# A change to a kernel

A Trainium2 kernel in raw Bass. Each change is traced through the code before it is run; then its result is given, and at the end why.

## The inputs

From the reference program:

~~~python
kernel_name = 'mk_decoder_postln_d4_seqx_r4_1b52d3'
~~~

The reference program's inputs, by name, type and shape:

~~~text
x: float32 [16, 128, 256]
ctx_1024: float32 [16, 128, 256]
mask_BxSxS2_if1: int32 [16, 128, 128]
L0_attn_W_u: float32 [256, 256]
L0_attn_b_u: float32 [256]
L0_attn_W_g: float32 [256, 256]
L0_attn_b_g: float32 [256]
L0_attn_A: float32 [256, 256]
L0_attn_Bm: float32 [256, 256]
L0_attn_Cm: float32 [256, 256]
L0_attn_D: float32 [256]
L0_xattn_tab_g: float32 [256]
L0_xattn_tab_b: float32 [256]
L0_xattn_vid_g: float32 [256]
L0_xattn_vid_b: float32 [256]
L0_xattn_Wq: float32 [256, 768]
L0_xattn_Wk: float32 [256, 768]
L0_xattn_Wv: float32 [256, 768]
L0_xattn_q_g: float32 [768]
L0_xattn_q_b: float32 [768]
L0_xattn_k_g: float32 [768]
L0_xattn_k_b: float32 [768]
L0_xattn_Wo: float32 [768, 256]
L0_xattn_bo: float32 [256]
L0_ffn_w_gate: float32 [1024, 256]
L0_ffn_w_up: float32 [1024, 256]
L0_ffn_w_down: float32 [256, 1024]
L1_attn_w_in: float32 [1024, 256]
L1_attn_b_in: float32 [1024]
L1_attn_w_conv: float32 [512, 1, 4]
L1_attn_b_conv: float32 [512]
L1_attn_w_x: float32 [784, 512]
L1_attn_b_x: float32 [784]
L1_attn_w_out: float32 [256, 512]
L1_attn_b_out: float32 [256]
L1_xattn_Wq: float32 [256, 256]
L1_xattn_bq: float32 [256]
L1_xattn_Wk: float32 [256, 256]
L1_xattn_bk: float32 [256]
L1_xattn_Wv: float32 [256, 256]
L1_xattn_bv: float32 [256]
L1_xattn_Wo: float32 [256, 256]
L1_xattn_bo: float32 [256]
L1_ffn_w_router: float32 [256, 8]
L1_ffn_w_up: float32 [7, 256, 1024]
L1_ffn_w_gate: float32 [7, 256, 1024]
L1_ffn_w_down: float32 [7, 1024, 256]
L1_ffn_ws_up: float32 [256, 1024]
L1_ffn_ws_gate: float32 [256, 1024]
L1_ffn_ws_down: float32 [1024, 256]
L2_attn_Wq: float32 [1024, 256]
L2_attn_Wk: float32 [128, 256]
L2_attn_Wv: float32 [128, 256]
L2_attn_Wo: float32 [256, 1024]
L2_xattn_w_q: float32 [256, 256]
L2_xattn_w_k: float32 [256, 256]
L2_xattn_w_v: float32 [256, 256]
L2_xattn_w_o: float32 [256, 256]
L2_xattn_b_o: float32 [256]
L2_ffn_Ws: float32 [256, 8]
L2_ffn_bs: float32 [8]
L2_ffn_W1: float32 [8, 256, 1024]
L2_ffn_b1: float32 [8, 1024]
L2_ffn_W2: float32 [8, 1024, 256]
L2_ffn_b2: float32 [8, 256]
L3_attn_Wq: float32 [256, 256]
L3_attn_bq: float32 [256]
L3_attn_Wk: float32 [256, 256]
L3_attn_bk: float32 [256]
L3_attn_Wv: float32 [256, 256]
L3_attn_bv: float32 [256]
L3_attn_Wg: float32 [256, 1]
L3_attn_bg: float32 [1]
L3_xattn_Wq: float32 [256, 256]
L3_xattn_Wk: float32 [256, 256]
L3_xattn_Wv: float32 [256, 256]
L3_xattn_Wo: float32 [256, 256]
L3_xattn_bo: float32 [256]
L3_ffn_gate_w: float32 [8, 256]
L3_ffn_expert_bias: float32 [8]
L3_ffn_w_up: float32 [8, 1024, 256]
L3_ffn_w_down: float32 [8, 256, 1024]
~~~

## The kernel

This version passes the check below. Parts that the changes do not touch are left out, as marked.

~~~python
import math
from contextlib import ExitStack
import numpy as np
import concourse.bass as bass
from concourse import mybir
ALU = mybir.AluOpType
ACT = mybir.ActivationFunctionType
AX = mybir.AxisListType
F32 = mybir.dt.float32
BF16 = mybir.dt.bfloat16
I32 = mybir.dt.int32
U32 = mybir.dt.uint32
P = 128
NB = 16
D = 256
KD = D // P
G = 4
NG = NB // G
GT = G * P
LN_EPS = 1e-5
MASKED = -3.0e38
SLOTS = 256
TILE_MAX = 24
ONE_CHOICE_TILES = (NB * P + 7 * (SLOTS - 1)) // SLOTS
class Core:
    def __init__(self, nc, ctx):
        self.nc = nc
        self.spent = []
        self.X = ctx.enter_context(nc.sbuf_tensor("X", [P, NB, D], F32))
        self.XT = ctx.enter_context(nc.sbuf_tensor("XT", [P, KD, NB * P], F32))
        self.CT = ctx.enter_context(nc.sbuf_tensor("CT", [P, KD, NB * P], F32))
        self.ident = ctx.enter_context(nc.sbuf_tensor("ident", [P, P], F32))
        self.identb = ctx.enter_context(nc.sbuf_tensor("ident_bf16", [P, P], BF16))
        self.ones = ctx.enter_context(nc.sbuf_tensor("ones", [P, P], F32))
# ... lines 35 to 38 left out
        self.zeros = ctx.enter_context(nc.sbuf_tensor("zeros", [P, 2 * D], F32))
        self.mhalf = ctx.enter_context(nc.sbuf_tensor("mhalf", [P, 1], F32))
def hold(eng, core):
    eng.sem_inc(core.held, 1)
class Stage:
    def __init__(self, core, name):
        self.core, self.nc, self.name = core, core.nc, name
# ... lines 46 to 52 left out
        core = self.core
# ... lines 54 to 59 left out
    def sb(self, name, shape, dt=F32):
        return self.ctx.enter_context(self.nc.sbuf_tensor(f"{self.name}_{name}", shape, dt))
    def ps(self, name, shape, dt=F32):
        return self.ctx.enter_context(self.nc.psum_tensor(f"{self.name}_{name}", shape, dt))
    def sem(self, name, primed=0):
        s = self.nc.alloc_semaphore(f"{self.name}_{name}")
        self.sems.append(s)
        if primed:
            self.primed.append((s, primed))
        return s
    def prime(self, eng):
        for s, n in self.primed:
            eng.sem_inc(s, n)
    def block(self):
        return self.ctx.enter_context(self.nc.Block())
# ... lines 75 to 80 left out
class Steps:
    def __init__(self, eng, sem, per):
        self.eng, self.sem, self.per = eng, sem, per
    def turn(self, b):
        self.b, self.k = b, 0
# ... lines 86 to 90 left out
    def end(self):
        assert self.k == self.per, f"{self.k} steps, {self.per} counted"
class Tail:
    def __init__(self, s, core, T):
        self.s, self.core, self.T = s, core, T
        self.xres = s.sb("xres", [P, D])
        self.r = s.sb("r", [P, D])
        self.stats = s.sb("stats", [P, 6])
        self.mv = s.sb("mv", [P, 2])
        self.ve = s.sb("ve", [P, 1])
        self.rstd = s.sb("rstd", [P, 1])
        self.xn = s.sb("xn", [P, D])
        self.y_ready = s.sem("y_ready")
        self.y_used = s.sem("y_used", 1)
        self.xres_ready = s.sem("xres_ready")
        self.ve_ready = s.sem("ve_ready")
        self.rstd_ready = s.sem("rstd_ready")
        self.xn_ready = s.sem("xn_ready", 1)
        self.x_stored = s.sem("x_stored", 1)
        self.xT_ready = s.sem("xT_ready", 1)
        self.xT_stored = s.sem("xT_stored", 1)
        self.STEPS = 3
    def pool_residual(self, pool, b, bias=None):
# ... lines 114 to 119 left out
    def pool(self, pool, b):
        pool.wait_ge(self.ve_ready, b + 1)
        pool.tensor_tensor(self.rstd[:], self.ve[:], self.core.mhalf[:], ALU.pow).then_inc(self.rstd_ready, 1)
        pool.wait_ge(self.xn_ready, b + 2)
        hold(pool, self.core)
        pool.tensor_copy(self.core.X[:, b, :], self.xn[:]).then_inc(self.x_stored, 1)
    def vector(self, dve, steps, b, y, scale=None):
# ... lines 127 to 136 left out
    def norm(self, dve, steps, b):
        steps.then(dve.bn_stats(self.stats[:], self.r[:]))
        dve.sem_inc(self.y_used, 1)
        steps.then(dve.bn_aggr(self.mv[:], self.stats[:]))
        dve.tensor_scalar(self.ve[:], self.mv[:, 1:2], LN_EPS, None, ALU.add).then_inc(self.ve_ready, 1)
        dve.wait_ge(self.xT_ready, b + 1)
        dve.wait_ge(self.x_stored, b + 1)
        dve.wait_ge(self.rstd_ready, b + 1)
        dve.tensor_scalar(self.xn[:], self.r[:], self.mv[:, 0:1], self.rstd[:], ALU.subtract,
                          ALU.mult).then_inc(self.xn_ready, 1)
    def tensor(self, pe, b):
        pe.wait_ge(self.xn_ready, b + 2)
        pe.wait_ge(self.xT_stored, b + 1)
        pe.transpose(self.T[:, 0, :], self.xn[:, 0:P], self.core.ident[:])
        pe.transpose(self.T[:, 1, :], self.xn[:, P:D], self.core.ident[:]).then_inc(self.xT_ready, 1)
    def scalar(self, act, b):
        act.wait_ge(self.xT_ready, b + 2)
        hold(act, self.core)
        act.copy(self.core.XT[:, :, bass.ts(b, P)], self.T[:]).then_inc(self.xT_stored, 1)
class GroupTail:
    def __init__(self, s, core, T):
        self.core, self.T = core, T
        self.xres, self.r, self.xn = (s.sb(n, [P, G, D]) for n in ("xres", "r", "xn"))
        self.stats, self.mv = s.sb("stats", [P, G, 6]), s.sb("mv", [P, G, 2])
        self.ve, self.rstd = s.sb("ve", [P, G]), s.sb("rstd", [P, G])
        self.y_ready = s.sem("y_ready")
        self.y_used = s.sem("y_used", 1)
        self.xres_ready = s.sem("xres_ready")
        self.ve_ready = s.sem("ve_ready")
        self.rstd_ready = s.sem("rstd_ready")
        self.xn_ready = s.sem("xn_ready", 1)
        self.x_stored = s.sem("x_stored", 1)
        self.xT_ready = s.sem("xT_ready", 1)
        self.xT_stored = s.sem("xT_stored", 1)
        self.STEPS = 3
    def pool_residual(self, pool, g, bias):
        pool.wait_ge(self.y_used, g + 1)
        hold(pool, self.core)
        pool.tensor_tensor(self.xres[:], self.core.X[:, bass.ts(g, G), :], bias.unsqueeze(1).to_broadcast([P, G, D]),
                           ALU.add).then_inc(self.xres_ready, 1)
    def pool(self, pool, g):
        pool.wait_ge(self.ve_ready, g + 1)
        pool.tensor_tensor(self.rstd[:], self.ve[:], self.core.mhalf[:].to_broadcast([P, G]),
                           ALU.pow).then_inc(self.rstd_ready, 1)
        pool.wait_ge(self.xn_ready, g + 2)
        hold(pool, self.core)
        pool.tensor_copy(self.core.X[:, bass.ts(g, G), :], self.xn[:]).then_inc(self.x_stored, 1)
    def vector(self, dve, steps, g, y, scale=None):
        dve.wait_ge(self.xn_ready, g + 1)
        dve.wait_ge(self.xres_ready, g + 1)
        dve.wait_ge(self.y_ready, g + 1)
        if scale is None:
            steps.then(dve.tensor_tensor(self.r[:], y, self.xres[:], ALU.add))
        else:
            steps.then(dve.scalar_tensor_tensor(out=self.r[:], in0=y, scalar=scale, in1=self.xres[:],
                                                op0=ALU.mult, op1=ALU.add))
        for q in range(G):
            ins = dve.bn_stats(self.stats[:, q, :], self.r[:, q, :])
        steps.then(ins)
        dve.sem_inc(self.y_used, 1)
        for q in range(G):
            ins = dve.bn_aggr(self.mv[:, q, :], self.stats[:, q, :])
        steps.then(ins)
        dve.tensor_scalar(self.ve[:].unsqueeze(2), self.mv[:, :, 1:2], LN_EPS, None, ALU.add).then_inc(self.ve_ready, 1)
        dve.wait_ge(self.xT_ready, g + 1)
        dve.wait_ge(self.x_stored, g + 1)
        dve.wait_ge(self.rstd_ready, g + 1)
        for q in range(G):
            ins = dve.tensor_scalar(self.xn[:, q, :], self.r[:, q, :], self.mv[:, q, 0:1], self.rstd[:, q:q + 1],
                                    ALU.subtract, ALU.mult)
        ins.then_inc(self.xn_ready, 1)
    def tensor(self, pe, g):
        pe.wait_ge(self.xn_ready, g + 2)
        pe.wait_ge(self.xT_stored, g + 1)
        for k in range(KD):
            for q in range(G):
                ins = pe.transpose(self.T[:, k, bass.ts(q, P)], self.xn[:, q, bass.ts(k, P)], self.core.ident[:])
        ins.then_inc(self.xT_ready, 1)
    def scalar(self, act, g):
# ... lines 216 to 240 stand in the diff
def clear_slots(sp, core):
    for slots in (core.XS, core.YS):
        n = slots.shape[0] // SLOTS
        sp.dma_start(slots.rearrange("(t p h) d -> p t (h d)", p=P, h=2),
                     core.zeros[:].unsqueeze(1).to_broadcast([P, n, 2 * D])).then_inc(core.dram_zeroed, 16)
def store(core, out):
    with Stage(core, "store") as s:
        stored = s.sem("stored")
        block = s.block()
        @block.sync
        def _(sp):
            sp.dma_start(out.rearrange("b t d -> t b d"), core.X[:]).then_inc(stored, 16)
            sp.wait_ge(stored, 16)
def l0_attn(core, a):
    J = 16
    NC = P // J
    Q = NB * NC
    with ExitStack() as keep:
        UB = keep.enter_context(core.nc.sbuf_tensor("scan_in", [P, KD, J, Q], F32))
        S = keep.enter_context(core.nc.sbuf_tensor("scan_state", [P, KD, J, Q], F32))
        l0_attn_inputs(core, a, UB, J, NC)
        l0_attn_scan(core, a, UB, S, J, NC, Q)
        l0_attn_out(core, a, S, NC)
def l0_attn_inputs(core, a, UB, J, NC):
# ... lines 265 to 335 stand in the diff
        power = [s.sb(f"power{j}", [P, KD, D]) for j in range(1, J + 1)]
        first = s.sb("first", [P, KD, NB, NC])
        ps = [[s.ps(f"ps{i}{m}", [P, 512]) for m in range(KD)] for i in range(2)]
        pq = [s.ps(f"pq{i}", [P, KD, D]) for i in range(2)]
        pf = [s.ps(f"pf{i}", [P, KD, D]) for i in range(2)]
        loaded = s.sem("loaded")
        zeroed = s.sem("zeroed")
        step_mm = s.sem("step_mm")
# ... lines 344 to 347 left out
        block = s.block()
        @block.sync
        def _(sp):
            sp.dma_start(power[0][:], a["L0_attn_AT"].rearrange("(k p) n -> p k n", p=P)).then_inc(loaded, 16)
            sp.dma_start(A[:], a["L0_attn_A"].rearrange("(k p) n -> p k n", p=P)).then_inc(loaded, 16)
            sp.wait_ge(loaded, 32)
        @block.scalar
        def _(act):
            for j in range(1, J):
                act.wait_ge(power_mm, j)
                act.copy(power[j][:], pq[j % 2][:]).then_inc(power_stored, 1)
        @block.tensor
        def _(pe):
# ... lines 361 to 380 left out
            pe.wait_ge(power_stored, J - 1)
# ... lines 382 to 388 left out
            pe.wait_ge(carried, NC - 1)
# ... lines 390 to 399 left out
        def _(dve):
            dve.memset(first[:], 0.0).then_inc(zeroed, 1)
            for m in range(KD):
                dve.tensor_copy(S[:, m, 0, :], UB[:, m, 0, :]).then_inc(stepped, 1)
            for j in range(1, J):
                for m in range(KD):
                    dve.wait_ge(step_mm, KD * (j - 1) + m + 1)
                    dve.tensor_tensor(S[:, m, j, :], ps[j % 2][m][:, 0:Q], UB[:, m, j, :], ALU.add).then_inc(stepped, 1)
            last = S[:, :, J - 1, :].rearrange("p k (b c) -> p k b c", c=NC)
            dve.wait_ge(stepped, KD * J)
            dve.wait_ge(zeroed, 1)
            dve.tensor_copy(first[:, :, :, 1], last[:, :, :, 0]).then_inc(carried, 1)
            for c in range(2, NC):
                dve.wait_ge(carry_mm, c - 1)
                dve.tensor_tensor(first[:, :, :, c], ps[0][0][:, 0:KD * NB].rearrange("p (k b) -> p k b", k=KD),
                                  last[:, :, :, c - 1], ALU.add).then_inc(carried, 1)
            for j in range(J):
                dve.wait_ge(fix_mm, j + 1)
                dve.tensor_tensor(S[:, :, j, :], pf[j % 2][:, :, 0:Q], S[:, :, j, :], ALU.add).then_inc(fixed, 1)
def l0_attn_out(core, a, S, NC):
# ... lines 420 to 431 stand in the diff
            sp.dma_start(Cm[:], a["L0_attn_CmT"].rearrange("(k p) n -> p k n", p=P)).then_inc(loaded, 16)
            sp.dma_start(Dt[:], a["L0_attn_D"].partition_broadcast(P)).then_inc(loaded, 16)
# ... lines 434 to 476 stand in the diff
    KI = INNER // P
    HALF = INNER // 2
    THIRD = KI // 2
    VX = DHX + 1
    LAST = NB - 1
    with Stage(core, "x0") as s:
        SCALE = float(DHX) ** -0.5
# ... lines 484 to 506 left out
        xres, r, xn = (s.sb(n, [P, D]) for n in ("xres", "r", "xn"))
# ... lines 508 to 515 left out
        loaded, cleared = s.sem("loaded"), s.sem("cleared")
        xs_ready, xm_ready, xv_ready, xr_ready = (s.sem(f"x_{n}") for n in ("stats", "moments", "var", "rstd"))
# ... lines 518 to 520 left out
        ws_ready, wm_ready, wv_ready, wr_ready = (s.sem(f"w_{n}") for n in ("stats", "moments", "var", "rstd"))
# ... lines 522 to 534 left out
        y_ready, r_ready, xres_ready = s.sem("y_ready"), s.sem("r_ready"), s.sem("xres_ready")
        rs_ready, rm_ready, rv_ready, rr_ready = (s.sem(f"r_{n}") for n in ("stats", "moments", "var", "rstd"))
        xn_ready, x_stored = s.sem("xn_ready"), s.sem("x_stored")
        xT_ready, xT_stored = s.sem("xT_ready"), s.sem("xT_stored")
        block = s.block()
# ... lines 540 to 564 left out
        def _(pool):
# ... lines 566 to 593 left out
            def residual(b, first=False):
                if not first:
                    pool.wait_ge(r_ready, b)
                hold(pool, core)
                pool.tensor_tensor(xres[:], core.X[:, b, :], bot[:], ALU.add).then_inc(xres_ready, 1)
            def root(b):
                pool.wait_ge(rv_ready, b + 1)
                pool.tensor_tensor(rr[:], ver[:], core.mhalf[:], ALU.pow).then_inc(rr_ready, 1)
            def store(b):
                pool.wait_ge(xn_ready, b + 1)
                hold(pool, core)
                pool.tensor_copy(core.X[:, b, :], xn[:]).then_inc(x_stored, 1)
# ... lines 606 to 630 left out
        def _(pe):
# ... lines 632 to 639 left out
            def project(w, src, t):
                for n in range(2):
                    for k in range(KD):
                        ins = pe.matmul(pB[:, n, 0:HALF], xlT[t][:, src + k, :], w[:, k, bass.ts(n, HALF)],
                                        start=(k == 0), stop=(k == KD - 1))
                return ins
# ... lines 646 to 681 left out
            def output(b):
                pe.wait_ge(oT_stored, b + 1)
                for k in range(KI):
                    ins = pe.matmul(y, oT[:, k, :], wo[:, k, :], start=(k == 0), stop=(k == KI - 1))
                ins.then_inc(y_ready, 1)
            def turn_back(b):
                pe.wait_ge(xn_ready, b + 1)
                for k in range(KD):
                    ins = pe.transpose(pX[:, k, :], xn[:, bass.ts(k, P)], core.ident[:])
                ins.then_inc(xT_ready, 1)
# ... lines 692 to 755 left out
        def _(act):
            act.wait_ge(loaded, LOADED)
            act.wait_ge(cleared, CLEARED)
            def inputs(b, t):
                act.wait_ge(xlT_ready, b + 1)
                for k in range(2 * KD):
                    ins = act.activation(xlT[t][:, k, :], pI[:, k, :], ACT.Identity,
                                         bias=bin_[:, k:k + 1], scale=gin[:, k:k + 1])
                ins.then_inc(xlT_stored, 1)
            def query(b):
                act.wait_ge(qT_ready, b + 1)
                for k in range(KI):
                    ins = act.activation(qT[:, k, :], pT[:, k // THIRD, bass.ts(k % THIRD, P)], ACT.Identity,
                                         bias=bqk[:, 0, k:k + 1], scale=gqk[:, 0, k:k + 1])
# ... lines 770 to 783 left out
            def turn_back(b):
                act.wait_ge(xT_ready, b + 1)
                hold(act, core)
                act.copy(core.XT[:, :, bass.ts(b, P)], pX).then_inc(xT_stored, 1)
# ... lines 788 to 810 left out
        def _(dve):
# ... lines 812 to 866 left out
            def residual(b):
# ... lines 868 to 877 left out
            def scaled(b, first=False):
                dve.wait_ge(rr_ready, b + 1)
                if not first:
                    dve.wait_ge(xT_ready, b)
                    dve.wait_ge(x_stored, b)
                dve.tensor_scalar(xn[:], r[:], mvr[:, 0:1], rr[:], ALU.subtract, ALU.mult).then_inc(xn_ready, 1)
# ... lines 884 to 926 left out
    steps.then(dve.scalar_tensor_tensor(out=out, in0=w, scalar=high, in1=below, op0=ALU.is_gt, op1=ALU.subtract))
def l0_ffn(core, a):
    F = 1024
    KF = F // P
    with ExitStack() as keep:
        wgb, wub, wdb = (keep.enter_context(core.nc.sbuf_tensor(n, [P, KD * F], BF16)) for n in ("wgb", "wub", "wdb"))
        m127 = keep.enter_context(core.nc.sbuf_tensor("m127", [P, 3], F32))
        identb = keep.enter_context(core.nc.sbuf_tensor("identb", [P, P], BF16))
# ... lines 935 to 942 left out
            chain = s.sem("vector_steps")
# ... lines 944 to 952 left out
            def _(pe):
                pe.wait_ge(summed, 3)
                pe.matmul(pt[:], core.ones[:], sums[:], start=True, stop=True).then_inc(total, 1)
# ... lines 956 to 972 left out
def l0_ffn_tokens(core, F, KF, wgb, wub, wdb, m127, identb):
    N = F // 512
    with Stage(core, "f0") as s:
        am, inv, sg, su, sd = (s.sb(n, [P, NB]) for n in ("am", "inv", "sg", "su", "sd"))
# ... lines 977 to 988 left out
        tail = Tail(s, core, pX)
        scaled = s.sem("scaled")
# ... lines 991 to 1000 left out
        block = s.block()
        @block.gpsimd
        def _(pool):
            s.prime(pool)
            with pool.Fori(0, NB) as b:
                tail.pool_residual(pool, b)
                tail.pool(pool, b)
# ... lines 1008 to 1130 left out
def l1_attn(core, a):
# ... lines 1132 to 1136 left out
    with ExitStack() as keep:
        def sb(name, shape):
            return keep.enter_context(core.nc.sbuf_tensor(name, shape, F32))
# ... lines 1140 to 1150 left out
            def _(sp):
                for i, name in enumerate(("L1_attn_w_inT", "L1_attn_w_xT", "L1_attn_w_outT")):
                    sp.dma_start(raw[i][:], a[name].rearrange("(k p) n -> p k n", p=P)).then_inc(loaded[i], 16)
                for i in range(3):
                    sp.wait_ge(loaded[i], 16)
            @block.tensor
            def _(pe):
                pe.wait_ge(summed, 3)
                pe.matmul(pt[:], core.ones[:], sums[:], start=True, stop=True).then_inc(total, 1)
# ... lines 1160 to 1175 left out
        with Stage(core, "a1") as s:
# ... lines 1177 to 1188 left out
            loaded = s.sem("loaded")
# ... lines 1190 to 1197 left out
            vsteps = s.sem("vector_steps")
# ... lines 1199 to 1217 left out
            def _(pe):
                def project(g):
# ... lines 1220 to 1233 left out
                def output(g):
# ... lines 1235 to 1252 left out
            def _(act):
                act.wait_ge(loaded, LOADED)
                act.wait_ge(zeroed, 2)
                def inputs(g, m):
# ... lines 1257 to 1259 left out
                    act.activation(xi[g % 2][:, m, :, PAD:], pA[m % 2][:].rearrange("p (s t) -> p s t", s=G), ACT.Identity,
                                   bias=b_in[:, m:m + 1], scale=mean[:, 0:1]).then_inc(in_stored, 1)
# ... lines 1262 to 1337 left out
def attention16(core, a, name, Wq, Wk, Wv, Wo=None, bq=None, bk=None, bv=None, bo=None,
                own=False, rope=False, mask=None, penalty=None):
# ... lines 1340 to 1382 left out
        xres, r, xn = (s.sb(n, [P, D]) for n in ("xres", "r", "xn"))
        stats, mv = s.sb("stats", [P, 6]), s.sb("mv", [P, 2])
        ve, rstd = s.sb("ve", [P, 1]), s.sb("rstd", [P, 1])
# ... lines 1386 to 1394 left out
        loaded = s.sem("loaded")
# ... lines 1396 to 1414 left out
        y_ready = s.sem("y_ready", 1)
        y_used = s.sem("y_used", 2)
        xres_ready = s.sem("xres_ready")
        r_ready, stats_ready, mv_ready = s.sem("r_ready"), s.sem("stats_ready"), s.sem("mv_ready")
        ve_ready, rstd_ready = s.sem("ve_ready"), s.sem("rstd_ready")
        xn_ready = s.sem("xn_ready")
        x_stored = s.sem("x_stored", 1)
        xT_ready = s.sem("xT_ready", 1)
        xT_stored = s.sem("xT_stored", 3)
        block = s.block()
# ... lines 1425 to 1481 left out
            def root(b):
                pool.wait_ge(ve_ready, b + 1)
                pool.tensor_tensor(rstd[:], ve[:], core.mhalf[:], ALU.pow).then_inc(rstd_ready, 1)
            def store(b):
                pool.wait_ge(xn_ready, b + 1)
                hold(pool, core)
                pool.tensor_copy(core.X[:, b, :], xn[:]).then_inc(x_stored, 1)
# ... lines 1489 to 1707 left out
            def turn_back(b):
                act.wait_ge(xT_ready, b + 2)
                hold(act, core)
                act.copy(core.XT[:, :, bass.ts(b, P)], pX[:, 0:KD, :]).then_inc(xT_stored, 1)
# ... lines 1712 to 1793 left out
            def scaled(b):
                dve.wait_ge(rstd_ready, b + 1)
                dve.wait_ge(xT_ready, b + 1)
                dve.wait_ge(x_stored, b + 1)
                dve.tensor_scalar(xn[:], r[:], mv[:, 0:1], rstd[:], ALU.subtract, ALU.mult).then_inc(xn_ready, 1)
# ... lines 1799 to 1851 left out
            loaded, out_ready, turned = s.sem("loaded"), s.sem("out_ready"), s.sem("turned")
            block = s.block()
            @block.sync
            def _(sp):
                sp.dma_start(m[:], a["mask_BxSxS2_if1"].rearrange("b q k -> q b k")).then_inc(loaded, 16)
                sp.wait_ge(loaded, 16)
            @block.tensor
            def _(pe):
                pe.wait_ge(out_ready, 1)
                for b in range(NB):
                    ins = pe.transpose(pm[:, b, :], out[:, b, :], core.identb[:])
                ins.then_inc(turned, 1)
            @block.vector
            def _(dve):
                dve.wait_ge(loaded, 16)
                dve.tensor_scalar(out[:], m[:], 0.0, MASKED, ALU.is_equal, ALU.mult).then_inc(out_ready, 1)
                dve.wait_ge(turned, 1)
                dve.tensor_copy(back[:], pm[:])
# ... lines 1870 to 1874 left out
def l3_attn(core, a):
    with core.nc.sbuf_tensor("score_weight", [P, NB, P], F32) as weight:
# ... lines 1877 to 1890 left out
        loaded = s.sem("loaded")
        wide = s.sem("wide")
        g_ready = s.sem("g_ready")
# ... lines 1894 to 1897 left out
        vs = s.sem("vector_steps")
        block = s.block()
        @block.sync
        def _(sp):
            sp.dma_start(wgc[:], a["L3_attn_Wg_cols"]).then_inc(loaded, 16)
            sp.dma_start(bgt[:], a["L3_attn_bg"].partition_broadcast(P)).then_inc(loaded, 16)
            sp.dma_start(dist[:], a["c_dist"]).then_inc(loaded, 16)
            sp.wait_ge(loaded, 48)
        @block.gpsimd
        def _(pool):
            s.prime(pool)
# ... lines 1909 to 1961 left out
def l2_attn(core, a):
    H = 8
# ... lines 1964 to 1978 left out
        tail = Tail(s, core, pX[:, 0:KD, :])
        LOADED = 16 * 7
        loaded = s.sem("loaded")
# ... lines 1982 to 1996 left out
        vsteps, tsteps = s.sem("vector_steps"), s.sem("tail_steps")
        block = s.block()
        @block.sync
        def _(sp):
            for dst, src in ((wq, "L2_attn_WqT"), (wk, "L2_attn_WkT"), (wv, "L2_attn_WvT"), (wo, "L2_attn_WoT")):
                sp.dma_start(dst[:], a[src].rearrange("(k p) n -> p k n", p=P)).then_inc(loaded, 16)
            for dst, src in ((peT, "c_peT"), (causal, "c_causal"), (pe0, "c_pe0")):
                sp.dma_start(dst[:], a[src]).then_inc(loaded, 16)
            sp.wait_ge(loaded, LOADED)
# ... lines 2006 to 2015 left out
            def turn(n, next1, next2, before):
                if before:
                    norm(n - 1)
                if next2:
                    stage_kv(n + 2)
# ... lines 2021 to 2157 left out
        loaded = s.sem("loaded")
        logit_ready = s.sem("logit_ready")
        block = s.block()
        @block.sync
        def _(sp):
            sp.dma_start(w[:], a[w_name].rearrange("(k p) n -> p k n", p=P)).then_inc(loaded, 16)
            sp.wait_ge(loaded, 16)
        @block.tensor
        def _(pe):
            pe.wait_ge(loaded, 16)
            for b in range(NB):
                for k in range(KD):
                    ins = pe.matmul(pl[:, b, :], core.XT[:, k, bass.ts(b, P)], w[:, k, :], start=(k == 0), stop=(k == KD - 1))
            ins.then_inc(logit_ready, 1)
        @block.vector
        def _(dve):
            dve.wait_ge(logit_ready, 1)
            dve.tensor_copy(logits[:], pl[:])
# ... lines 2176 to 2182 left out
def route_top(core, a, name, W, top, bias_name=None, picks=()):
    wide = [P, NB, E8]
    with Stage(core, name) as s:
        m = s.sb("m", [P, NB])
        t, both = (s.sb(n, wide) for n in ("t", "both"))
        order, bias = s.sb("order", [P, E8]), s.sb("bias", [P, E8])
        loaded, shifted, exped, chain = s.sem("loaded"), s.sem("shifted"), s.sem("exped"), s.sem("vector_steps")
        LOADED = 16 * (1 + bool(bias_name))
        block = s.block()
        @block.sync
        def _(sp):
            sp.dma_start(order[:], a["c_order"]).then_inc(loaded, 16)
            if bias_name:
                sp.dma_start(bias[:], a[bias_name].partition_broadcast(P)).then_inc(loaded, 16)
            sp.wait_ge(loaded, LOADED)
        @block.scalar
        def _(act):
            act.wait_ge(shifted, 1)
            act.activation(t[:], t[:], ACT.Exp).then_inc(exped, 1)
# ... lines 2202 to 2232 left out
def route_choice(core, a, name, W, chosen):
    KEEP = NB * P // E8
    PER = 3
    TURNS = 10
    MARKS = (1 << PER) - 1
    wide = [P, NB, E8]
    with Stage(core, name) as s:
# ... lines 2240 to 2251 left out
        loaded = s.sem("loaded")
# ... lines 2253 to 2256 left out
        chain = s.sem("vector_steps")
        HALF = NB // 2
        block = s.block()
        @block.sync
        def _(sp):
            sp.dma_start(steps_of[:], a["c_marks"]).then_inc(loaded, 16)
            sp.dma_start(tri[:], a["c_before"]).then_inc(loaded, 16)
            sp.wait_ge(loaded, 32)
# ... lines 2265 to 2283 left out
        def _(dve):
# ... lines 2285 to 2291 left out
            for i in range(TURNS):
# ... lines 2293 to 2300 left out
                weight = float(1 << (PER * (TURNS - 1 - i)))
# ... lines 2302 to 2322 left out
class Dispatch:
    def __init__(self, core, keep, name, choices):
        def sb(n, shape, dt=F32):
            return keep.enter_context(core.nc.sbuf_tensor(f"{name}_{n}", shape, dt))
        self.picks = [sb(f"pick{c}", [P, NB, E8]) for c in range(choices)]
        self.slot = [sb(f"slot{c}", [P, NB], U32) for c in range(choices)]
        self.weight = [sb(f"weight{c}", [P, NB]) for c in range(choices)]
# ... lines 2330 to 2334 left out
        sel, before, pos, t = (s.sb(n, wide) for n in ("sel", "before", "pos", "t"))
# ... lines 2336 to 2342 left out
        loaded, selected, ranked, chain = s.sem("loaded"), s.sem("selected"), s.sem("ranked"), s.sem("vector_steps")
        block = s.block()
        @block.sync
        def _(sp):
            sp.dma_start(tri[:], a["c_before"]).then_inc(loaded, 16)
            sp.dma_start(full[:], a["c_full_tiles"]).then_inc(loaded, 16)
            sp.dma_start(tile[:], a["c_tile"]).then_inc(loaded, 16)
            sp.wait_ge(loaded, 48)
# ... lines 2351 to 2405 left out
        block = s.block()
        @block.gpsimd
        def _(pool):
            scatter_tokens(pool, core, d, scattered)
def tile_experts(core, a, name, TILES, d, up, down, act_fn, gate=None, b1=None, lists=None):
    H = SLOTS // P
    XS = core.XS.rearrange("(t h p) d -> t p h d", h=H, p=P)
    YS = core.YS.rearrange("(t h p) d -> t p h d", h=H, p=P)
    with Stage(core, name) as s:
# ... lines 2415 to 2420 left out
        sg = [s.sb(f"sg{i}", [P, SLOTS]) for i in range(2)] if gate else None
# ... lines 2422 to 2429 left out
        loaded = [s.sem(f"loaded{i}") for i in range(2)]
        x_loaded = [s.sem(f"x_loaded{i}") for i in range(2)]
        xT_ready = s.sem("xT_ready")
        xT_stored = s.sem("xT_stored")
        u_ready = s.sem("u_ready")
        g_done = s.sem("g_done")
        h_done = s.sem("h_done", 2)
        y_ready = s.sem("y_ready", 2 * H)
        y_used = s.sem("y_used", 2)
        stored = [s.sem(f"stored{i}") for i in range(2)]
        ys_free = s.sem("ys_free", 2)
        block = s.block()
# ... lines 2442 to 2496 left out
        def transpose(pe, x):
            for h in range(H):
                for k in range(KD):
                    ins = pe.transpose(pT[:, k, bass.ts(h, P)], x[:, h, bass.ts(k, P)], core.ident[:])
            ins.then_inc(xT_ready, 1)
# ... lines 2502 to 2531 left out
        def _(act):
            with act.Fori(0, TILES // 2) as i:
                for u in range(2):
# ... lines 2535 to 2538 left out
                    for m in range(KH):
# ... lines 2540 to 2543 left out
                        elif b1:
                            act.activation(hT[:, m, :], pU[m % 2][:, 0, :], act_fn,
                                           bias=b1c[u][:, m:m + 1]).then_inc(h_done, 1)
# ... lines 2547 to 2570 left out
class Lists:
    def __init__(self, core, keep, name):
        H = SLOTS // P
        self.row = keep.enter_context(core.nc.sbuf_tensor(f"{name}_row", [P, E8, H], U32))
        self.weight = keep.enter_context(core.nc.sbuf_tensor(f"{name}_slot_weight", [P, E8, H], F32))
def list_chosen(core, a, name, W, chosen, lists):
    H = SLOTS // P
# ... lines 2578 to 2583 left out
        before, slot, rest = (s.sb(n, wide) for n in ("before", "slot", "rest"))
# ... lines 2585 to 2589 left out
        loaded, ranked, chain, moved = s.sem("loaded"), s.sem("ranked"), s.sem("vector_steps"), s.sem("moved")
# ... lines 2591 to 2594 left out
        block = s.block()
# ... lines 2596 to 2607 left out
        def _(pool):
            s.prime(pool)
# ... lines 2610 to 2666 left out
def shared_net(core, a, name, acc, d):
    U = 2
    LAST = E8 - 1
    with Stage(core, name) as s:
# ... lines 2671 to 2673 left out
        sg = [s.sb(f"sg{i}", [P, GT]) for i in range(2)]
# ... lines 2675 to 2677 left out
        loaded = s.sem("loaded")
        scattered = s.sem("scattered")
        u_ready = s.sem("u_ready")
        g_done = s.sem("g_done")
        h_done = s.sem("h_done", 2)
        y_ready = s.sem("y_ready", 2)
        y_used = s.sem("y_used", 2)
        block = s.block()
        @block.sync
        def _(sp):
            sp.dma_start(wu[:], a["L1_ffn_up8"][LAST].rearrange("(k p) n -> p k n", p=P)).then_inc(loaded, 16)
            sp.dma_start(wg[:], a["L1_ffn_gate8"][LAST].rearrange("(k p) n -> p k n", p=P)).then_inc(loaded, 16)
            sp.dma_start(wd[:], a["L1_ffn_down8"][LAST].rearrange("(k p) n -> p k n", p=P)).then_inc(loaded, 16)
            sp.wait_ge(loaded, 48)
        @block.gpsimd
        def _(pool):
            s.prime(pool)
            scatter_tokens(pool, core, d, scattered)
# ... lines 2696 to 2737 left out
def add_outputs(core, a, name, W, d=None, shared=None, b2=None, own_norm=False):
    choices = len(d.slot) if d else 1
    with Stage(core, name) as s:
        got = [s.sb(f"got{c}", [P, NB, D]) for c in range(choices)]
        y, r, xn = s.sb("y", [P, G, D]), s.sb("r", [P, G, D]), s.sb("xn", [P, G, D])
        stats, mv = s.sb("stats", [P, G, 6]), s.sb("mv", [P, G, 2])
        ve, rstd = s.sb("ve", [P, G]), s.sb("rstd", [P, G])
        T = s.ps("T", [P, KD, G, P])
        arrived = [s.sem(f"arrived{g}") for g in range(NG)]
        got_ready = s.sem("got_ready")
        ve_ready, rstd_ready = s.sem("ve_ready"), s.sem("rstd_ready")
        xn_ready = s.sem("xn_ready")
        x_stored = s.sem("x_stored", 1)
        xT_ready = s.sem("xT_ready", 1)
        xT_stored = s.sem("xT_stored", 1)
        vsteps = s.sem("vector_steps")
        if b2:
# ... lines 2755 to 2757 left out
            pb = s.ps("pb", [P, G, D])
            loaded, cleared = s.sem("loaded"), s.sem("cleared")
# ... lines 2760 to 2764 left out
        block = s.block()
# ... lines 2766 to 2827 left out
        def _(dve):
# ... lines 2829 to 2846 left out
            with dve.Fori(0, NG) as g:
# ... lines 2848 to 2881 left out
                normalize(g, NORMS - 1, r, xn).then_inc(xn_ready, 1)
                steps.end()
def expert_weights(core, keep, name):
    return keep.enter_context(core.nc.sbuf_tensor(name + "_W", [P, NB, E8], F32))
# ... lines 2886 to 2922 left out
def constants():
# ... lines 2924 to 2932 left out
    return {
        "c_peT": np.ascontiguousarray(pe.T),
        "c_pe0": np.ascontiguousarray(pe[0:1].T),
        "c_causal": np.where(t[:, None] >= t[None, :], 0.0, MASKED).astype(np.float32),
        "c_order": np.broadcast_to(8.0 - np.arange(8, dtype=np.float32), (P, 8)).copy(),
        "c_full_tiles": np.broadcast_to(SLOTS * np.arange(NB * P // SLOTS, dtype=np.float32), (P, NB * P // SLOTS)).copy(),
        "c_tile": np.broadcast_to(np.arange(TILE_MAX, dtype=np.float32), (P, TILE_MAX)).copy(),
        "c_slot": np.broadcast_to(np.arange(SLOTS, dtype=np.float32), (P, SLOTS)).copy(),
# ... lines 2941 to 2952 left out
            -np.isin(t[:, None] % 64 - np.arange(3)[None, :], (0, 8, 16)).astype(np.float32)[:, :, None], (P, 3, P))),
        "c_ident": np.eye(P, dtype=np.float32),
        "c_dist": (2.0 - np.abs(t[:, None] - t[None, :])).astype(np.float32),
        "c_cos": np.cos(angle).astype(np.float32),
        "c_sin": (sign * np.sin(angle)).astype(np.float32),
    }
STAGES = [l0_attn, l0_xattn, l0_ffn, l1_attn, l1_xattn, l1_ffn, l2_attn, l2_xattn, l2_ffn, l3_attn, l3_xattn, l3_ffn]
# ... lines 2960 to 2966 stand in the diff
TRANSPOSED = ["L0_attn_W_u", "L0_attn_W_g", "L0_attn_Bm", "L0_attn_A", "L0_attn_Cm",
              "L1_xattn_Wq", "L1_xattn_Wk", "L1_xattn_Wv", "L1_xattn_Wo",
              "L2_xattn_w_q", "L2_xattn_w_k", "L2_xattn_w_v", "L2_xattn_w_o",
              "L2_attn_Wq", "L2_attn_Wk", "L2_attn_Wv", "L2_attn_Wo",
              "L0_ffn_w_gate", "L0_ffn_w_up", "L0_ffn_w_down", "L1_attn_w_in", "L1_attn_w_x", "L1_attn_w_out",
              "L3_ffn_gate_w", "L3_ffn_w_up", "L3_ffn_w_down"]
COLUMNS = ["L0_attn_b_u", "L0_attn_b_g", "L3_attn_Wg",
# ... lines 2974 to 2976 left out
def kernel(**inputs):
# ... lines 2978 to 2983 left out
    arrays["xT"] = np.ascontiguousarray(inputs["x"].reshape(NB * P, D).T)
    arrays["ctxT"] = np.ascontiguousarray(inputs["ctx_1024"].reshape(NB * P, D).T)
    for name in TRANSPOSED:
        arrays[name + "T"] = np.ascontiguousarray(np.swapaxes(arrays[name], -1, -2))
    for name in COLUMNS:
        arrays[name + "_cols"] = np.ascontiguousarray(arrays[name].reshape(-1, P).T)
    for name in ("L1_xattn_Wq", "L1_xattn_Wk"):
        arrays[name + "T_partner"] = np.ascontiguousarray(arrays[name + "T"][:, partner_columns()])
    for name in ("L1_xattn_bq", "L1_xattn_bk"):
        arrays[name + "_cols_partner"] = np.ascontiguousarray(arrays[name][partner_columns()].reshape(-1, P).T)
    arrays["L1_attn_b_in_cols"] = np.ascontiguousarray(arrays["L1_attn_b_in"][:4 * P].reshape(-1, P).T)
# ... lines 2995 to 3006 left out
~~~

## The check

Each version is built for the chip and then run in the instruction-level simulator with its race detector on. The run must end, and the outputs must be finite and agree with the reference within bounds. A version can fail by a data race, a semaphore race, a deadlock, NaN or inf, wrong values, a read of memory that it has not written, or a refusal by the build. The simulator fills memory that was never written with NaN and refuses most reads of bytes that still belong to an earlier tile. The race detector takes semaphore waits and drains, with what follows from them, as order. Queue order serves between TensorE's matmuls and transposes, except in the row-tile case below; on another engine it does not order a compute instruction's write after an earlier compute instruction's read, whatever the distance. It also counts as data races, when nothing orders them, two engines on one PSUM bank and 32-partition quadrant, reads included; two matmuls from different row tiles of one tiling mode into one bank and quadrant; and two Pool instructions in which different Q7 cores both read or both write the same 16 partitions, the cores being counted from each operand's start partition. A wait on an engine's compute instruction covers its earlier compute instructions. Most reads of SBUF or PSUM bytes last written under another tensor's name are refused, padding included.

## Change 1, to the kernel above

~~~diff
--- before.py
+++ after.py
@@ -216,25 +216,6 @@
         act.wait_ge(self.xT_ready, g + 2)
         hold(act, self.core)
         act.copy(self.core.XT[:, :, bass.ts(g, GT)], self.T[:]).then_inc(self.xT_stored, 1)
-def setup(core, a):
-    with Stage(core, "setup") as s:
-        loaded = s.sem("loaded")
-        made = s.sem("made")
-        block = s.block()
-        @block.sync
-        def _(sp):
-            sp.dma_start(core.XT[:], a["xT"].rearrange("(k p) n -> p k n", p=P)).then_inc(loaded, 16)
-            sp.dma_start(core.ident[:], a["c_ident"]).then_inc(loaded, 16)
-            sp.wait_ge(loaded, 32)
-        @block.gpsimd
-        def _(pool):
-            pool.memset(core.zeros[:], 0.0).then_inc(made, 1)
-            pool.memset(core.ones[:], 1.0).then_inc(made, 1)
-            pool.memset(core.mhalf[:], -0.5).then_inc(made, 1)
-        @block.vector
-        def _(dve):
-            dve.wait_ge(loaded, 32)
-            dve.tensor_copy(core.identb[:], core.ident[:])
 def load_rest(sp, core, a, loaded):
     sp.dma_start(core.X[:], a["x"].rearrange("b t d -> t b d")).then_inc(loaded, 16)
     sp.dma_start(core.CT[:], a["ctxT"].rearrange("(k p) n -> p k n", p=P)).then_inc(loaded, 16)
@@ -265,71 +246,114 @@
     with Stage(core, "uin") as s:
         Wu, Wg, Bm = (s.sb(n, [P, KD, D]) for n in ("Wu", "Wg", "Bm"))
         bu, bg = (s.sb(n, [P, KD]) for n in ("bu", "bg"))
-        gl, sg, u = (s.sb(n, [P, KD, GT]) for n in ("gl", "sg", "u"))
-        pu, pg, pb = (s.ps(n, [P, KD, GT]) for n in ("pu", "pg", "pb"))
-        loaded = s.sem("loaded")
+        gl = s.sb("gl", [P, NG, KD, GT])
+        sg, u = ([s.sb(f"{n}{i}", [P, KD, GT]) for i in range(2)] for n in ("sg", "u"))
+        pug = [s.ps(f"pug{i}", [P, KD, GT]) for i in range(2)]
+        pb = [s.ps(f"pb{i}", [P, KD, GT]) for i in range(2)]
+        x_loaded = [s.sem(f"x_loaded{g}") for g in range(NG)]
+        u_loaded, g_loaded, b_loaded = s.sem("u_loaded"), s.sem("g_loaded"), s.sem("b_loaded")
+        ident_loaded = s.sem("ident_loaded")
         rest_loaded = s.sem("rest_loaded")
-        ug_ready = s.sem("ug_ready")
-        gelu_ready = s.sem("gelu_ready", 1)
-        sig_ready = s.sem("sig_ready", 1)
-        u_ready = s.sem("u_ready", 1)
-        ub_ready = s.sem("ub_ready", 1)
-        ub_stored = s.sem("ub_stored", 1)
+        made = s.sem("made")
+        u_ready, g_ready = s.sem("u_ready"), s.sem("g_ready")
+        gelu_ready, sig_ready = s.sem("gelu_ready"), s.sem("sig_ready")
+        input_ready = s.sem("input_ready")
+        ub_ready, ub_stored = s.sem("ub_ready"), s.sem("ub_stored")
         block = s.block()
         @block.sync
         def _(sp):
-            for dst, name in ((Wu, "L0_attn_W_uT"), (Wg, "L0_attn_W_gT"), (Bm, "L0_attn_BmT")):
-                sp.dma_start(dst[:], a[name].rearrange("(k p) n -> p k n", p=P)).then_inc(loaded, 16)
-            for dst, name in ((bu, "L0_attn_b_u_cols"), (bg, "L0_attn_b_g_cols")):
-                sp.dma_start(dst[:], a[name]).then_inc(loaded, 16)
-            sp.wait_ge(loaded, 80)
+            def weight(dst, name, sem):
+                sp.dma_start(dst[:], a[name].rearrange("(k p) n -> p k n", p=P)).then_inc(sem, 16)
+            def tokens(g):
+                sp.dma_start(core.XT[:, :, bass.ts(g, GT)],
+                             a["xT"][:, g * GT:(g + 1) * GT].rearrange("(k p) n -> p k n", p=P)).then_inc(x_loaded[g], 16)
+            weight(Wu, "L0_attn_W_uT", u_loaded)
+            tokens(0)
+            sp.dma_start(bu[:], a["L0_attn_b_u_cols"]).then_inc(u_loaded, 16)
+            for g in range(1, NG):
+                tokens(g)
+            weight(Wg, "L0_attn_W_gT", g_loaded)
+            sp.dma_start(bg[:], a["L0_attn_b_g_cols"]).then_inc(g_loaded, 16)
+            weight(Bm, "L0_attn_BmT", b_loaded)
+            sp.dma_start(core.ident[:], a["c_ident"]).then_inc(ident_loaded, 16)
+            sp.wait_ge(b_loaded, 16)
             load_rest(sp, core, a, rest_loaded)
+            sp.wait_ge(made, 1)
             clear_slots(sp, core)
             sp.wait_ge(rest_loaded, 32)
         @block.gpsimd
         def _(pool):
-            s.prime(pool)
+            pool.memset(core.zeros[:], 0.0).then_inc(made, 1)
+            pool.memset(core.ones[:], 1.0).then_inc(made, 1)
+            pool.memset(core.mhalf[:], -0.5).then_inc(made, 1)
+            pool.wait_ge(ident_loaded, 16)
+            pool.tensor_copy(core.identb[:], core.ident[:]).then_inc(made, 1)
         @block.tensor
         def _(pe):
-            pe.wait_ge(loaded, 80)
-            with pe.Fori(0, NG) as g:
-                pe.wait_ge(sig_ready, g + 1)
-                for m in range(KD):
-                    for w, out in ((Wu, pu), (Wg, pg)):
-                        for k in range(KD):
-                            ins = pe.matmul(out[:, m, :], w[:, k, bass.ts(m, P)], core.XT[:, k, bass.ts(g, GT)],
-                                            start=(k == 0), stop=(k == KD - 1))
-                ins.then_inc(ug_ready, 1)
-                pe.wait_ge(ub_stored, g + 1)
-                pe.wait_ge(u_ready, g + 2)
+            def project(out, w, g):
                 for m in range(KD):
                     for k in range(KD):
-                        ins = pe.matmul(pb[:, m, :], Bm[:, k, bass.ts(m, P)], u[:, k, :],
+                        ins = pe.matmul(out[:, m, :], w[:, k, bass.ts(m, P)], core.XT[:, k, bass.ts(g, GT)],
+                                        start=(k == 0), stop=(k == KD - 1))
+                return ins
+            def products(g):
+                pe.wait_ge(input_ready, g + 1)
+                if g >= 2:
+                    pe.wait_ge(ub_stored, g - 1)
+                for m in range(KD):
+                    for k in range(KD):
+                        ins = pe.matmul(pb[g % 2][:, m, :], Bm[:, k, bass.ts(m, P)], u[g % 2][:, k, :],
                                         start=(k == 0), stop=(k == KD - 1))
                 ins.then_inc(ub_ready, 1)
+            pe.wait_ge(u_loaded, 32)
+            for g in range(NG):
+                pe.wait_ge(x_loaded[g], 16)
+                if g >= 2:
+                    pe.wait_ge(gelu_ready, g - 1)
+                project(pug[g % 2], Wu, g).then_inc(u_ready, 1)
+            pe.wait_ge(g_loaded, 32)
+            pe.wait_ge(b_loaded, 16)
+            for g in range(NG):
+                if g < 2:
+                    pe.wait_ge(gelu_ready, g + 3)
+                else:
+                    pe.wait_ge(sig_ready, g - 1)
+                project(pug[g % 2], Wg, g).then_inc(g_ready, 1)
+                if g:
+                    products(g - 1)
+            products(NG - 1)
         @block.scalar
         def _(act):
-            act.wait_ge(loaded, 80)
-            with act.Fori(0, NG) as g:
+            act.wait_ge(u_loaded, 32)
+            for g in range(NG):
                 act.wait_ge(u_ready, g + 1)
-                act.wait_ge(ug_ready, g + 1)
                 for m in range(KD):
-                    ins = act.activation(gl[:, m, :], pu[:, m, :], ACT.Gelu, bias=bu[:, m:m + 1])
+                    ins = act.activation(gl[:, g, m, :], pug[g % 2][:, m, :], ACT.Gelu, bias=bu[:, m:m + 1])
                 ins.then_inc(gelu_ready, 1)
+            act.wait_ge(g_loaded, 32)
+            for g in range(NG):
+                act.wait_ge(g_ready, g + 1)
+                if g >= 2:
+                    act.wait_ge(input_ready, g - 1)
                 for m in range(KD):
-                    ins = act.activation(sg[:, m, :], pg[:, m, :], ACT.Sigmoid, bias=bg[:, m:m + 1])
+                    ins = act.activation(sg[g % 2][:, m, :], pug[g % 2][:, m, :], ACT.Sigmoid, bias=bg[:, m:m + 1])
                 ins.then_inc(sig_ready, 1)
         @block.vector
         def _(dve):
-            with dve.Fori(0, NG) as g:
+            def store(g):
                 dve.wait_ge(ub_ready, g + 1)
-                dve.wait_ge(sig_ready, g + 2)
-                dve.tensor_tensor(u[:], gl[:], sg[:], ALU.mult).then_inc(u_ready, 1)
-                dve.wait_ge(ub_ready, g + 2)
                 for m in range(KD):
-                    ins = dve.tensor_copy(UB[:, m, :, bass.ts(g, G * NC)],
-                                          pb[:, m, :].rearrange("p (q j) -> p j q", j=J))
+                    ins = dve.tensor_copy(UB[:, m, :, g * G * NC:(g + 1) * G * NC],
+                                          pb[g % 2][:, m, :].rearrange("p (q j) -> p j q", j=J))
                 ins.then_inc(ub_stored, 1)
+            for g in range(NG):
+                dve.wait_ge(sig_ready, g + 1)
+                if g >= 2:
+                    dve.wait_ge(ub_ready, g - 1)
+                dve.tensor_tensor(u[g % 2][:], gl[:, g, :, :], sg[g % 2][:], ALU.mult).then_inc(input_ready, 1)
+                if g:
+                    store(g - 1)
+            store(NG - 1)
 def l0_attn_scan(core, a, UB, S, J, NC, Q):
     with Stage(core, "scan") as s:
         A = s.sb("A", [P, KD, D])
@@ -420,12 +444,20 @@
     with Stage(core, "yout") as s:
         Cm = s.sb("Cm", [P, KD, D])
         Dt = s.sb("Dt", [P, D])
-        sb_ = s.sb("state", [P, KD, GT])
-        y = s.ps("y", [P, G, D])
-        tail = GroupTail(s, core, s.ps("T", [P, KD, GT]))
+        state = [s.sb(f"state{i}", [P, KD, GT]) for i in range(2)]
+        xres, r, xn = ([s.sb(f"{n}{i}", [P, G, D]) for i in range(2)] for n in ("xres", "r", "xn"))
+        stats, mv = ([s.sb(f"{n}{i}", [P, G, w]) for i in range(2)] for n, w in (("stats", 6), ("mv", 2)))
+        ve, rstd = ([s.sb(f"{n}{i}", [P, G]) for i in range(2)] for n in ("ve", "rstd"))
+        y = [s.ps(f"y{i}", [P, G, D]) for i in range(2)]
+        T = [s.ps(f"T{i}", [P, KD, GT]) for i in range(2)]
         loaded = s.sem("loaded")
         state_ready = s.sem("state_ready")
-        self_steps = s.sem("vector_steps")
+        y_ready = s.sem("y_ready")
+        xres_ready = s.sem("xres_ready")
+        r_ready, stats_ready, mv_ready = s.sem("r_ready"), s.sem("stats_ready"), s.sem("mv_ready")
+        ve_ready, rstd_ready = s.sem("ve_ready"), s.sem("rstd_ready")
+        xn_ready, x_stored = s.sem("xn_ready"), s.sem("x_stored")
+        xT_ready, xT_stored = s.sem("xT_ready"), s.sem("xT_stored")
         block = s.block()
         @block.sync
         def _(sp):
@@ -434,43 +466,104 @@
             sp.wait_ge(loaded, 32)
         @block.gpsimd
         def _(pool):
-            s.prime(pool)
             pool.wait_ge(loaded, 32)
-            with pool.Fori(0, NG) as g:
-                tail.pool_residual(pool, g, Dt[:])
-                tail.pool(pool, g)
+            def residual(g):
+                if g >= 2:
+                    pool.wait_ge(r_ready, g - 1)
+                pool.tensor_tensor(xres[g % 2][:], core.X[:, G * g:G * (g + 1), :],
+                                   Dt[:].unsqueeze(1).to_broadcast([P, G, D]), ALU.add).then_inc(xres_ready, 1)
+            def root(g):
+                pool.wait_ge(ve_ready, g + 1)
+                pool.tensor_tensor(rstd[g % 2][:], ve[g % 2][:], core.mhalf[:].to_broadcast([P, G]),
+                                   ALU.pow).then_inc(rstd_ready, 1)
+            def store(g):
+                pool.wait_ge(xn_ready, g + 1)
+                pool.tensor_copy(core.X[:, G * g:G * (g + 1), :], xn[g % 2][:]).then_inc(x_stored, 1)
+            residual(0)
+            residual(1)
+            for g in range(NG):
+                root(g)
+                if g + 2 < NG:
+                    residual(g + 2)
+                if g:
+                    store(g - 1)
+            store(NG - 1)
         @block.tensor
         def _(pe):
             pe.wait_ge(loaded, 32)
-            with pe.Fori(0, NG) as g:
+            def output(g):
                 pe.wait_ge(state_ready, g + 1)
-                pe.wait_ge(tail.y_used, g + 1)
+                if g >= 2:
+                    pe.wait_ge(r_ready, g - 1)
                 for q in range(G):
                     for k in range(KD):
-                        ins = pe.matmul(y[:, q, :], sb_[:, k, bass.ts(q, P)], Cm[:, k, :], start=(k == 0), stop=(k == KD - 1))
-                ins.then_inc(tail.y_ready, 1)
-                tail.tensor(pe, g)
-        @block.vector
-        def _(dve):
-            steps = Steps(dve, self_steps, tail.STEPS)
-            with dve.Fori(0, NG) as g:
-                steps.turn(g)
-                tail.vector(dve, steps, g, y[:])
-                steps.end()
+                        ins = pe.matmul(y[g % 2][:, q, :], state[g % 2][:, k, bass.ts(q, P)], Cm[:, k, :],
+                                        start=(k == 0), stop=(k == KD - 1))
+                ins.then_inc(y_ready, 1)
+            def turn_back(g):
+                pe.wait_ge(xn_ready, g + 1)
+                if g >= 2:
+                    pe.wait_ge(xT_stored, g - 1)
+                for k in range(KD):
+                    for q in range(G):
+                        ins = pe.transpose(T[g % 2][:, k, bass.ts(q, P)], xn[g % 2][:, q, bass.ts(k, P)], core.ident[:])
+                ins.then_inc(xT_ready, 1)
+            output(0)
+            output(1)
+            for g in range(2, NG):
+                output(g)
+                turn_back(g - 2)
+            turn_back(NG - 2)
+            turn_back(NG - 1)
         @block.scalar
         def _(act):
             def states(g):
-                hold(act, core)
+                if g >= 2:
+                    act.wait_ge(y_ready, g - 1)
                 for k in range(KD):
-                    ins = act.copy(sb_[:, k, :].rearrange("p (q j) -> p j q", j=P // NC),
-                                   S[:, k, :, bass.ts(g, G * NC)])
+                    ins = act.copy(state[g % 2][:, k, :].rearrange("p (q j) -> p j q", j=P // NC),
+                                   S[:, k, :, g * G * NC:(g + 1) * G * NC])
                 ins.then_inc(state_ready, 1)
-            states(0)
-            with act.Fori(0, NG - 1) as g:
-                act.wait_ge(tail.y_ready, g + 1)
-                states(g + 1)
-                tail.scalar(act, g)
-            tail.scalar(act, NG - 1)
+            def turn_back(g):
+                act.wait_ge(xT_ready, g + 1)
+                act.copy(core.XT[:, :, g * GT:(g + 1) * GT], T[g % 2][:]).then_inc(xT_stored, 1)
+            for g in range(NG):
+                states(g)
+            for g in range(NG):
+                turn_back(g)
+        @block.vector
+        def _(dve):
+            def moments(g):
+                dve.wait_ge(xres_ready, g + 1)
+                dve.wait_ge(y_ready, g + 1)
+                if g >= 2:
+                    dve.wait_ge(xn_ready, g - 1)
+                dve.tensor_tensor(r[g % 2][:], y[g % 2][:], xres[g % 2][:], ALU.add).then_inc(r_ready, 1)
+                dve.wait_ge(r_ready, g + 1)
+                for q in range(G):
+                    ins = dve.bn_stats(stats[g % 2][:, q, :], r[g % 2][:, q, :])
+                ins.then_inc(stats_ready, 1)
+                dve.wait_ge(stats_ready, g + 1)
+                for q in range(G):
+                    ins = dve.bn_aggr(mv[g % 2][:, q, :], stats[g % 2][:, q, :])
+                ins.then_inc(mv_ready, 1)
+                dve.wait_ge(mv_ready, g + 1)
+                dve.tensor_scalar(ve[g % 2][:].unsqueeze(2), mv[g % 2][:, :, 1:2], LN_EPS, None,
+                                  ALU.add).then_inc(ve_ready, 1)
+            def scaled(g):
+                dve.wait_ge(rstd_ready, g + 1)
+                if g >= 2:
+                    dve.wait_ge(xT_ready, g - 1)
+                    dve.wait_ge(x_stored, g - 1)
+                for q in range(G):
+                    ins = dve.tensor_scalar(xn[g % 2][:, q, :], r[g % 2][:, q, :], mv[g % 2][:, q, 0:1],
+                                            rstd[g % 2][:, q:q + 1], ALU.subtract, ALU.mult)
+                ins.then_inc(xn_ready, 1)
+            moments(0)
+            for g in range(1, NG):
+                moments(g)
+                scaled(g - 1)
+            scaled(NG - 1)
 def l0_xattn(core, a):
     H, DHX = 12, 64
     INNER = H * DHX
@@ -2960,7 +3053,6 @@
 def build(nc, a, out):
     with ExitStack() as ctx:
         core = Core(nc, ctx)
-        setup(core, a)
         for stage in STAGES:
             stage(core, a)
         store(core, out)
~~~

### Trace

1. The hunks, in order.
 - `setup` is deleted: loads of `core.XT` and `core.ident`, memsets of `zeros`, `ones`, `mhalf`, and the DVE copy into `identb`.
 - `l0_attn_inputs` ("uin") is unrolled. `gl` gets one slot per group; `sg`, `u`, `pug`, `pb` get two each. There are per-group `x_loaded[g]` semaphores and separate weight semaphores, and the setup work moves in.
 - `l0_attn_out` ("yout") has `GroupTail` replaced by unrolled code with two copies of `state`, `xres`, `r`, `xn`, `stats`, `mv`, `ve`, `rstd`, `y`, `T`. The primed semaphores and `hold` calls go.
 - `build` drops the `setup` call.

2. Space. PSUM in uin: `pug` is [P,2,512] fp32, 4 KiB or two banks, times two; `pb` is the same. Total 8 banks, 16 KiB, exactly the partition. In yout, `y` [P,4,256] is 4 KiB times two and `T` is 4 KiB times two: 8 banks again. The scan stage also fills 8 (four `ps`, two `pq`, two `pf`), so no bank is held outside the stages. SBUF in uin: weights 6 KiB, `gl` 16, `sg` 8, `u` 8, about 38 KiB, beside UB and S at 32 and X, XT, CT at 48 plus small tensors. Lines 35 to 38 are left out, but this is far under the roughly 208 KiB the Trainium skill gives in its SBUF page.

3. Who now writes what `setup` wrote? `tokens(g)` writes the four XT slices; PE waits `x_loaded[g]` at 16 before reading each. `core.ident` has its own semaphore, and Pool does `pool.wait_ge(ident_loaded, 16)` before `tensor_copy(core.identb...)`. The copy is SBUF to SBUF, legal on Pool. `ones` and `mhalf` are memset by Pool; the first printed reader of `mhalf` is `root` in yout, on the same engine and after the uin block. PE first needs `ident` in yout, after Pool's wait and the end of the block. All are written under their own names.

4. `clear_slots` reads `core.zeros` by DMA. Does the wait name the right memset? `sp.wait_ge(made, 1)`: `zeros` is Pool's first increment of `made`, and later ones come from the same engine in order. A wait met by a later increment would still cover the earlier instruction. No other engine increments `made`.

5. Load semaphores. `u_loaded` receives Wu and bu, 32 in all, and PE and ACT wait for 32. `g_loaded` receives Wg and bg, 32, and both engines wait for 32. `b_loaded` receives 16, awaited by SP and PE. Every shared semaphore is awaited at its full total, so the DMA page's warning about partial counts does not bite.

6. uin, `pug`. U pass: g=0,1 are free; g=2 waits `gelu_ready` 1 and g=3 waits 2, the Gelu reads of the same slot. Gate pass: g=0 waits `gelu_ready` 3 (Gelu of group 2, last reader of slot 0); g=1 waits 4; g=2 waits `sig_ready` 1; g=3 waits 2. Each covers both ACT instructions because the last one increments. ACT reads slot i only after `u_ready` or `g_ready` reaches that group. PE may write the other slot then, in different banks.

7. uin, `sg`, `u`, `pb`. ACT at g=2 waits `input_ready` 1, so multiply 0 has finished reading `sg[0]`. DVE at g=2 waits `ub_ready` 1, so products(0) has finished reading `u[0]`; g=3 waits 2. products(2) waits `ub_stored` 1, the DVE copy out of `pb[0]`; products(3) waits 2. DVE reads `gl` after `sig_ready` g+1, and those Sigmoids come after every Gelu on ACT, so `gl[:, g]` is covered. Shapes: `pb[:, m, :]` viewed as j=16 by q=32 matches UB [16, 32], since G*NC = 32.

8. Does uin cycle? PE: gate 0, gate 1, products 0 (needs multiply 0), gate 2 (sig 1), products 1, gate 3 (sig 2), products 2 (input 3, stored 1), products 3. DVE: multiply 0, multiply 1, store 0, multiply 2 (sig 3, ub 1), store 1, multiply 3 (sig 4, ub 2), store 2, store 3. products 1 needs only multiply 1, and multiply 2 needs gate 2, issued before products 1. The order runs through.

9. yout, PE and ACT buffers. `states(2)` overwrites `state[0]` after `y_ready` 1; `states(3)` after 2. `output(2)` overwrites `y[0]` after `r_ready` 1, its only reader being the add. `turn_back(2)` on PE overwrites `T[0]` after `xT_stored` 1. `output(g)` waits `state_ready` g+1. ACT writes XT slices that no other yout engine reads.

10. yout, DVE same-engine order, where queue order does not suffice. In `moments(2)`, `xn_ready` 1 means the last instruction of scaled(0) completed, so `r[0]` and `mv[0]` have been read. `stats[0]` was read by bn_aggr 0, closed by the `mv_ready` 1 wait. `ve[0]` was read by Pool's root(0); scaled(0) waited `rstd_ready` 1 on DVE before moments(2). Inside a turn, waits on `r_ready`, `stats_ready`, `mv_ready` separate each write from its read, including the pointer scalar `mv[:, q, 0:1]`.

11. yout, Pool. Does root(2) overwrite `rstd[0]` while scaled(0) reads it? It waits `ve_ready` 3, and that instruction follows DVE's wait on `xn_ready` 1, so scaled(0) is finished. residual(2) waits `r_ready` 1 before rewriting `xres[0]`. store(g) writes X slices read by residual(g); `xn_ready` g+1 descends from `xres_ready` g+1, closing the write after read. scaled(2) rewrites `xn[0]` after `xT_ready` 1 and `x_stored` 1, both readers. All Pool operands start at partition 0, so each core keeps its own partitions.

12. Does yout cycle? Pool: residual 0, 1, root 0, residual 2, root 1, residual 3, store 0, root 2, store 1, root 3, store 2, store 3. DVE: moments 0, 1, scaled 0, moments 2, scaled 1, moments 3, scaled 2, scaled 3. scaled 0 needs root 0; root 1 needs moments 1, already issued; scaled 2 needs root 2, store 0 and PE turn_back 0. PE: output 0, 1, 2, turn 0, output 3, turn 1, 2, 3. moments 3 needs output 3, which follows turn 0, which needs scaled 0. ACT's four `states` need only `y_ready` 2, after which it drains T. Every wait is met by earlier work.

13. Removed `hold` and `s.prime`. `hold` is only `eng.sem_inc(core.held, 1)`; the new slices use plain integers and their buffers are ordered by explicit waits. Any use of `held` elsewhere is in lines left out. No new semaphore is primed, and the counts above start at zero accordingly. The scan stage also prints no priming.

14. Values: the sums, biases, residual with Dt, epsilon and `pow` are as in the old formulas; all four groups are processed in both stages.

15. Weighing: no fault found. The riskiest new access is Pool's write of `rstd[0]` in root(2), which has no direct wait; `dve.wait_ge(xn_ready, g - 1)` in `moments`, carried by `ve_ready`, closes it. The remaining doubt lies in the hidden Stage lines. The forecast is a pass.

Verdict before the run: it passes the check (chance of passing: 90 in 100).

### Result

The version passed the check. It also gave the right result on a Trainium2 chip.

## Why change 1 passed

A near version failed with a data race:

~~~text
RaceCondition: Single-core race (core 0)
WRITE(yout_r0) without proper synchronization with prior op READ(yout_r0) which is DVE instruction #89, but this WRITE is only synchronized with DVE instructions through #87.
Prior Instruction I-818 : DVE TensorScalarPtr wait:S[yout_rstd_ready]>=1 out=[dt.float32@yout_xn0_set:[[1024, 128], [1, 256]]] in=[dt.float32@yout_r0_set:[[1024, 128], [1, 256]], dt.float32@yout_mv0_set:[[8, 128], [1, 1]], dt.float32@yout_rstd0_set:[[4, 128], [1, 1]]] op0=AluOpType.subtract reverse0=False op1=AluOpType.mult reverse1=False apply_transpose=False is_tensor_scalar_addr=False is_scalar_tensor_tensor=False is_tensor_tensor_scan=False negate_second_output=False 
[cut]
~~~

From that version to this one:

~~~diff
--- before.py
+++ after.py
@@ -458,5 +458,5 @@
         ve_ready, rstd_ready = s.sem("ve_ready"), s.sem("rstd_ready")
         xn_ready, x_stored = s.sem("xn_ready"), s.sem("x_stored")
-        xT_ready = s.sem("xT_ready")
+        xT_ready, xT_stored = s.sem("xT_ready"), s.sem("xT_stored")
         block = s.block()
         @block.sync
@@ -503,4 +503,6 @@
             def turn_back(g):
                 pe.wait_ge(xn_ready, g + 1)
+                if g >= 2:
+                    pe.wait_ge(xT_stored, g - 1)
                 for k in range(KD):
                     for q in range(G):
@@ -516,5 +518,4 @@
         @block.scalar
         def _(act):
-            xT_stored = s.sem("xT_stored")
             def states(g):
                 if g >= 2:
@@ -536,4 +537,6 @@
                 dve.wait_ge(xres_ready, g + 1)
                 dve.wait_ge(y_ready, g + 1)
+                if g >= 2:
+                    dve.wait_ge(xn_ready, g - 1)
                 dve.tensor_tensor(r[g % 2][:], y[g % 2][:], xres[g % 2][:], ALU.add).then_inc(r_ready, 1)
                 dve.wait_ge(r_ready, g + 1)
~~~

The easiest place to break in yout is DVE's reuse of slot 0. `moments(2)` writes `r[0]` right after `scaled(0)` has read it, with queue order alone between the two. The line that keeps it right is `dve.wait_ge(xn_ready, g - 1)`, which is 1 at g=2: the last of the four `tensor_scalar` instructions of `scaled(0)` carries that increment, and the wait covers the earlier three.

The near version lacked this line, and its message names the tensor and the earlier read. The writing instruction is cut, but only the add in `moments` writes `r`. The prior read is I-818, which waits on `yout_rstd_ready` >= 1 and reads `yout_r0`: the first instruction of `scaled(0)`, DVE #89. The write of `yout_r0` was synchronized only through #87, likely the last `bn_aggr` of group 1, through the `mv_ready` wait. Its other waits, `xres_ready` 3 and `y_ready` 3, lead back no further than `ve_ready` 1, the end of `moments(0)`, which Pool's `root(0)` awaited before `residual(2)`.

The deciding rule comes from the check as stated: on an engine other than TensorE, queue order does not order a compute instruction's write after an earlier compute instruction's read, whatever the distance.

The near version also had no `pe.wait_ge(xT_stored, g - 1)` before rewriting `T[0]`. Its printed message does not reach that, so that race is not run.

The trace in hindsight. The forecast was right. Step 10 decided it: it took `xn_ready` 1 as proof that `r[0]` and `mv[0]` had been read before `moments(2)`, the very line the near version lacked. Step 9 closed the `T[0]` reuse by `xT_stored` 1. Step 15 chose `rstd[0]` as the riskiest access rather than `r[0]`, but rested it on the same `xn_ready` wait. Steps 2, 3 and 13 leaned partly on left-out lines (lines 35 to 38, unseen readers of `ident` and `mhalf`, other uses of `held`). The pass settles, for the check, the moved setup, the dropped priming and holds, and the hand-run wait orders.

To carry over. When a loop is unrolled over two slots, check that waits or drains, with what follows from them, order each rewrite of a slot after that slot's last reader, a reader on the same Vector queue included.
